# Separate release of the high and low adjacency split buffers in a two-pass graph layer kernel

A Trainium2 kernel in raw Bass, reviewed for correctness before it was run.

## The reference

~~~python
import numpy as np
import jax
import jax.numpy as jnp
def _softmax(x, axis=-1):
    return jax.nn.softmax(x, axis=axis)
def _gelu(x):
    return jax.nn.gelu(x, approximate=True)
def _silu(x):
    return jax.nn.silu(x)
def _sigmoid(x):
    return jax.nn.sigmoid(x)
def _layernorm(x, axis=-1, eps=1e-05):
    m = jnp.mean(x, axis=axis, keepdims=True)
    v = jnp.var(x, axis=axis, keepdims=True)
    return (x - m) / jnp.sqrt(v + eps)
def _scatter_add(tgt, idx, src, axis=0):
    return tgt.at[idx].add(src)
def _segment_sum(src, seg, n):
    return jax.ops.segment_sum(src, seg, n)
kernel_name = 'mk_adj_preln_d2_adj_r2_1192e4'
def setup_inputs(seed: int=0):
    np.random.seed(seed)
    _w = jnp.asarray
    def _rec_inputs():
        import jax
        import jax.numpy as jnp
        _gk = jax.random.key(seed)
        x = -8.776e-05 + 1 * jax.random.normal(jax.random.fold_in(_gk, 1), (10000, 128), jnp.float32)
        _w = (1.0 + jnp.arange(10000, dtype=jnp.float32)) ** (-0.5)
        _w = _w / _w.mean()
        _pij = jnp.clip(0.0004 * _w[:, None] * _w[None, :], 0.0, 1.0)
        _a = jax.random.uniform(jax.random.fold_in(_gk, 2), (10000, 10000)) < _pij
        _a = jnp.logical_or(_a, jnp.eye(10000, dtype=bool))
        _af = _a.astype(jnp.float32)
        _af = _af * jax.random.uniform(jax.random.fold_in(_gk, 3), (10000, 10000), jnp.float32, 0.05, 1)
        adj = _af
        return (x, adj)
    x, adj = _rec_inputs()
    def _L0_gnn_setup():
        import jax, jax.numpy as jnp
        import numpy as np
        N_USER = 10000
        N_ITEM = 10000
        HID = 128
        key = jax.random.key(seed)
        k1, k2, k3, k4, k5, k6, k7 = jax.random.split(key, 7)
        scale = 1.0 / np.sqrt(HID)
        return {'user_feat': jax.random.normal(k1, (N_USER, HID), dtype=jnp.float32), 'item_feat': jax.random.normal(k2, (N_ITEM, HID), dtype=jnp.float32), 'adj': jax.random.uniform(k3, (N_USER, N_ITEM), dtype=jnp.float32), 'W_item': jax.random.uniform(k4, (HID, HID), dtype=jnp.float32, minval=-scale, maxval=scale), 'b_item': jax.random.uniform(k5, (HID,), dtype=jnp.float32, minval=-scale, maxval=scale), 'W_user': jax.random.uniform(k6, (HID, HID), dtype=jnp.float32, minval=-scale, maxval=scale), 'b_user': jax.random.uniform(k7, (HID,), dtype=jnp.float32, minval=-scale, maxval=scale)}
    _L0_gnn_all = _L0_gnn_setup()
    _L0_gnn_in = {k: v for k, v in _L0_gnn_all.items() if k in ('item_feat', 'W_item', 'b_item', 'W_user', 'b_user')}
    del _L0_gnn_all
    def _L1_gnn_setup():
        import jax, jax.numpy as jnp
        import numpy as np
        N = 4096
        F_IN = 128
        F_OUT = 128
        key = jax.random.key(seed)
        k1, k2, k3, k4 = jax.random.split(key, 4)
        x = jax.random.normal(k1, (N, F_IN), dtype=jnp.float32)
        adj = jax.random.uniform(k2, (N, N), dtype=jnp.float32)
        bound = 1.0 / np.sqrt(F_IN)
        W = jax.random.uniform(k3, (F_OUT, F_IN), minval=-bound, maxval=bound, dtype=jnp.float32)
        b = jax.random.uniform(k4, (F_OUT,), minval=-bound, maxval=bound, dtype=jnp.float32)
        return {'x': x, 'adj': adj, 'W': W, 'b': b}
    _L1_gnn_all = _L1_gnn_setup()
    _L1_gnn_in = {k: v for k, v in _L1_gnn_all.items() if k in ('W', 'b')}
    del _L1_gnn_all
    return {'x': x, 'adj': adj, 'L0_gnn_item_feat': _L0_gnn_in['item_feat'], 'L0_gnn_W_item': _L0_gnn_in['W_item'], 'L0_gnn_b_item': _L0_gnn_in['b_item'], 'L0_gnn_W_user': _L0_gnn_in['W_user'], 'L0_gnn_b_user': _L0_gnn_in['b_user'], 'L1_gnn_W': _L1_gnn_in['W'], 'L1_gnn_b': _L1_gnn_in['b']}
def reference(x, adj, L0_gnn_item_feat, L0_gnn_W_item, L0_gnn_b_item, L0_gnn_W_user, L0_gnn_b_user, L1_gnn_W, L1_gnn_b):
    import jax
    import jax.numpy as jnp
    def _L0_gnn_ref(user_feat, item_feat, adj, W_item, b_item, W_user, b_user):
        import jax, jax.numpy as jnp
        import numpy as np
        N_USER = 10000
        N_ITEM = 10000
        HID = 128
        h = item_feat @ W_item.T + b_item
        b = user_feat @ W_user.T + b_user
        return jax.nn.relu(adj @ h + b)
    def _L1_gnn_ref(x, adj, W, b):
        import jax, jax.numpy as jnp
        import numpy as np
        N = 4096
        F_IN = 128
        F_OUT = 128
        rowsum = adj.sum(axis=1)
        d_inv_sqrt = jnp.power(rowsum, -0.5)
        d_inv_sqrt = jnp.where(jnp.isinf(d_inv_sqrt), 0.0, d_inv_sqrt)
        adj_norm = d_inv_sqrt[:, None] * adj * d_inv_sqrt[None, :]
        h = adj_norm @ x
        return h @ W.T + b
    h = jnp.maximum(_layernorm(x, axis=-1), 0.0)
    x = x + _L0_gnn_ref(h, L0_gnn_item_feat, adj, L0_gnn_W_item, L0_gnn_b_item, L0_gnn_W_user, L0_gnn_b_user)
    h = jnp.maximum(_layernorm(x, axis=-1), 0.0)
    x = x + _L1_gnn_ref(h, adj, L1_gnn_W, L1_gnn_b)
    return x
_drawn_inputs = setup_inputs
def setup_inputs(seed=0):
    import zlib
    import numpy as np
    out = dict(_drawn_inputs(seed))
    spreads = {}
    factors = {}
    for name, (base, spread) in spreads.items():
        noise = np.random.default_rng([zlib.crc32(name.encode()), seed]).standard_normal(out[name].shape)
        drawn = base * np.exp(spread * noise) if base else spread * noise
        out[name] = jnp.asarray(drawn.astype(out[name].dtype))
    for name, factor in factors.items():
        out[name] = (out[name] * factor).astype(out[name].dtype)
    return out
~~~

## The kernel before

This version passed the check below.

~~~python
import concourse.bass as bass
from concourse import mybir
N, F = 10000, 128
P = 125
C = 4
R = P * C
NB = N // R
K = N // R
HALF = K // 2
RAW, SPLIT, STAGE = 5, 2, 4
LO, HI, ONE, W = 0, F, 2 * F, 2 * F + 2
EPS = 1e-5
LINKS1, LINKS2 = 24, 1
def chunks(p, b, k):
    return (p - 1) * NB * K + b * K + k + 1
def loads(p, b, k):
    return (p - 1) * NB * K // RAW + b * (K // RAW) + k // RAW + 1
def earlier(p, b, k, d):
    if p == 1 and isinstance(b, int) and b == 0 and k < d:
        return None
    return chunks(p, b, k) - d
def features(p, k):
    return (p - 1) * K + k + 1
def gnn_kernel(nc, adj, items_t, xs, wi, wu, w, bi, bu, bl, out):
    f32, f32r = mybir.dt.float32, mybir.dt.float32r
    ALU, ACT = mybir.AluOpType, mybir.ActivationFunctionType
    x1_dram = nc.dram_tensor("x1_and_d", (NB, P, C * F + C), f32, kind="Internal").ap()
    h2_dram = nc.dram_tensor("scaled_h2", (NB, P, C * F), f32, kind="Internal").ap()
    def sb(name, shape, dt=f32):
        return nc.alloc_sbuf_tensor(name, shape, dt)
    feat = sb("feat", [128, K, C, W], f32r)
    raw = sb("raw", [128, RAW, C, R])
    a_hi = sb("a_hi", [128, SPLIT, C, R], f32r)
    a_lo = sb("a_lo", [128, SPLIT, C, R], f32r)
    item_t = sb("item_t", [128, STAGE, R])
    stage = sb("stage", [128, STAGE, C, F])
    s_nat = sb("s_nat", [128, C, W])
    first_half = sb("first_half", [128, R])
    s_t = sb("s_t", [128, R])
    x_in = sb("x_in", [128, C, F])
    h0 = sb("h0", [128, C, F])
    h0_t = sb("h0_t", [128, R])
    x1d = sb("x1d", [128, C * F + C])
    h2 = sb("h2", [128, C, F])
    h2s = sb("h2s", [128, C, F])
    x1_in = sb("x1_in", [128, C * F + C])
    tmp = sb("tmp", [128, C, F])
    res = sb("res", [128, C, F])
    wi_sb, wu_sb, w_sb = sb("wi_sb", [128, F]), sb("wu_sb", [128, F]), sb("w_sb", [128, F])
    bi_sb, bu_sb, bl_sb = sb("bi_sb", [128, F]), sb("bu_sb", [128, F]), sb("bl_sb", [128, F])
    ident = sb("ident", [128, P])
    stats = sb("stats", [128, C, 6])
    diff = sb("diff", [128, C])
    neg_mean = sb("neg_mean", [128, C])
    nonzero = sb("nonzero", [128, C])
    val = sb("val", [128, 2 * C])
    rec = sb("rec", [128, 2 * C])
    root = sb("root", [128, 2 * C])
    newt = sb("newt", [128, 2 * C])
    rs = sb("rs", [128, 2 * C])
    shift = sb("shift", [128, C])
    banks = [nc.alloc_psum_tensor(f"product{c}", [128, 512], f32) for c in range(C)]
    nat = nc.alloc_psum_tensor("nat", [128, 512], f32)
    h0_ps = nc.alloc_psum_tensor("h0_ps", [128, 512], f32)
    h1_ps = nc.alloc_psum_tensor("h1_ps", [128, 512], f32)
    def sem(name):
        return nc.alloc_semaphore(name)
    raw_loaded = [sem(f"raw_loaded{i}") for i in range(RAW)]
    item_loaded = [sem(f"item_loaded{i}") for i in range(STAGE)]
    stage_loaded = [sem(f"stage_loaded{i}") for i in range(STAGE)]
    consts_loaded = sem("consts_loaded")
    x_loaded, x1_loaded = sem("x_loaded"), sem("x1_loaded")
    h1_product, h1_ready = sem("h1_product"), sem("h1_ready")
    ones_ready, feat_hi_ready, feat_lo_ready = sem("ones_ready"), sem("feat_hi_ready"), sem("feat_lo_ready")
    a_hi_ready, a_lo_ready, chunk_used = sem("a_hi_ready"), sem("a_lo_ready"), sem("chunk_used")
    first_half_saved, s_ready = sem("first_half_saved"), sem("s_ready")
    subrow_done, subrow_saved, ident_ready = sem("subrow_done"), sem("subrow_saved"), sem("ident_ready")
    x_rec, x_root, x_norm = sem("x_rec"), sem("x_root"), sem("x_norm")
    h0_ready, h0_turned, h0_t_ready = sem("h0_ready"), sem("h0_turned"), sem("h0_t_ready")
    nat_ready = sem("nat_ready")
    x1_rec, x1_root, x1_norm = sem("x1_rec"), sem("x1_root"), sem("x1_norm")
    h2_ready, h2s_ready, res_ready = sem("h2_ready"), sem("h2s_ready"), sem("res_ready")
    x1_stored, h2_stored, out_stored = sem("x1_stored"), sem("h2_stored"), sem("out_stored")
    dve_link = sem("dve_link")
    block = nc.Block()
    with block:
        @block.sync
        def _(sp):
            def load_chunk(p, b, k):
                old = earlier(p, b, k, RAW)
                if old is not None:
                    sp.wait_ge(a_lo_ready, old)
                sp.dma_start(raw[:, k % RAW], adj[b, :, k]).then_inc(raw_loaded[k % RAW], 16)
            def load_features(p, k):
                if p == 1:
                    if k >= STAGE:
                        sp.wait_ge(h1_product, k - STAGE + 1)
                    sp.dma_start(item_t[:, k % STAGE], items_t[k]).then_inc(item_loaded[k % STAGE], 16)
                else:
                    sp.wait_ge(feat_lo_ready, features(2, k) - STAGE)
                    sp.wait_ge(h2_stored, 16 * (k + 1))
                    sp.dma_start(stage[0:P, k % STAGE], h2_dram[k]).then_inc(stage_loaded[k % STAGE], 16)
            def store_out(n):
                sp.wait_ge(res_ready, n + 1)
                sp.dma_start(out[n], res[0:P]).then_inc(out_stored, 16)
            def stream(p, b, first=False):
                if first:
                    load_features(p, 0)
                for k in range(K):
                    load_chunk(p, b, k)
                    if first and k + 1 < K:
                        load_features(p, k + 1)
                    if k == 12 and p == 2 and not first:
                        store_out(b - 1)
            for p in (1, 2):
                stream(p, 0, first=True)
                with sp.Fori(1, NB) as b:
                    stream(p, b)
            store_out(NB - 1)
            sp.wait_ge(x1_stored, 16 * NB)
            sp.wait_ge(h2_stored, 16 * NB)
            sp.wait_ge(out_stored, 16 * NB)
        @block.gpsimd
        def _(pool):
            nc.gpsimd.memset(ident[:], 0.0).then_inc(ident_ready, 1)
            nc.gpsimd.memset(feat[:, :, :, ONE:W].bitcast(f32), 1.0).then_inc(ones_ready, 1)
            pool.wait_ge(ident_ready, 1)
            nc.gpsimd.affine_select(out=ident[:], in_=ident[:], compare_op=ALU.not_equal, fill=1.0,
                                    base=0, pattern=[[-1, P]], channel_multiplier=1).then_inc(ident_ready, 1)
        @block.scalar
        def _(act):
            for dst, src in ((wi_sb, wi), (wu_sb, wu), (w_sb, w)):
                act.dma_start(dst[:], src).then_inc(consts_loaded, 16)
            for dst, src in ((bi_sb, bi), (bu_sb, bu), (bl_sb, bl)):
                act.dma_start(dst[0:P], src).then_inc(consts_loaded, 16)
            def split_features(p, k):
                if p == 1:
                    act.wait_ge(h1_ready, k + 1)
                else:
                    act.wait_ge(stage_loaded[k % STAGE], 16 * (k // STAGE + 1))
                    act.wait_ge(chunk_used, chunks(1, NB - 1, k))
                nc.scalar.activation(feat[0:P, k, :, HI:HI + F], stage[0:P, k % STAGE], ACT.Copy).then_inc(
                    feat_hi_ready, 1)
            def split_chunk(p, b, k):
                act.wait_ge(raw_loaded[k % RAW], 16 * loads(p, b, k))
                old = earlier(p, b, k, SPLIT)
                if old is not None:
                    act.wait_ge(chunk_used, old)
                nc.scalar.activation(a_hi[0:P, k % SPLIT], raw[0:P, k % RAW], ACT.Copy).then_inc(a_hi_ready, 1)
            def tail1(n, k):
                if k == 1:
                    for c in range(C):
                        if c < C - 1:
                            act.wait_ge(subrow_done, (C - 1) * n + c + 1)
                        else:
                            act.wait_ge(chunk_used, chunks(1, n, K - 1))
                        nc.scalar.activation(s_nat[0:P, c], banks[c][0:P, 0:W], ACT.Copy).then_inc(subrow_saved, 1)
                if k == 2:
                    act.wait_ge(x_rec, n + 1)
                    nc.scalar.activation(root[0:P, 0:C], rec[0:P, 0:C], ACT.Sqrt).then_inc(x_root, 1)
                if k == 4:
                    act.wait_ge(x_norm, n + 1)
                    for c in range(C):
                        last = nc.scalar.activation(h0[0:P, c], x_in[0:P, c], ACT.Relu,
                                                    scale=rs[0:P, c:c + 1], bias=shift[0:P, c:c + 1])
                    last.then_inc(h0_ready, 1)
                if k == 6:
                    act.wait_ge(h0_turned, n + 1)
                    nc.scalar.activation(h0_t[:], h0_ps[:, 0:R], ACT.Copy).then_inc(h0_t_ready, 1)
                if k == 12:
                    act.wait_ge(x1_rec, n + 1)
                    nc.scalar.activation(root[0:P], rec[0:P], ACT.Sqrt).then_inc(x1_root, 1)
                if k == 14:
                    act.wait_ge(x1_norm, n + 1)
                    for c in range(C):
                        last = nc.scalar.activation(h2[0:P, c], x1d[0:P, c * F:(c + 1) * F], ACT.Relu,
                                                    scale=rs[0:P, c:c + 1], bias=shift[0:P, c:c + 1])
                    last.then_inc(h2_ready, 1)
                    act.dma_start(x1_dram[n], x1d[0:P]).then_inc(x1_stored, 16)
                if k == 15:
                    act.wait_ge(h2_ready, n + 1)
                    for c in range(C):
                        last = nc.scalar.activation(h2s[0:P, c], h2[0:P, c], ACT.Copy,
                                                    scale=x1d[0:P, C * F + c:C * F + c + 1])
                    last.then_inc(h2s_ready, 1)
                if k == 16:
                    act.wait_ge(h2s_ready, n + 1)
                    act.dma_start(h2_dram[n], h2s[0:P]).then_inc(h2_stored, 16)
                if k == K - 1:
                    act.wait_ge(h2_stored, 16 * (n + 1))
            def load_rows(p, b, first):
                if p == 1:
                    if not first:
                        act.wait_ge(x1_norm, b)
                    act.dma_start(x_in[0:P], xs[b]).then_inc(x_loaded, 16)
                else:
                    if first:
                        act.wait_ge(x1_stored, 16 * (NB - 1))
                    else:
                        act.wait_ge(res_ready, b)
                    act.dma_start(x1_in[0:P], x1_dram[b]).then_inc(x1_loaded, 16)
            def stream(p, b, first=False):
                if first:
                    split_features(p, 0)
                for k in range(K):
                    split_chunk(p, b, k)
                    if first and k + 1 < K:
                        split_features(p, k + 1)
                    if k == HALF and p == 2:
                        act.wait_ge(chunk_used, chunks(p, b, HALF - 1))
                        if not first:
                            act.wait_ge(s_ready, b)
                        nc.scalar.activation(first_half[:], banks[0][:, 0:R], ACT.Copy).then_inc(first_half_saved, 1)
                    if p == 1 and not first:
                        tail1(b - 1, k)
                    if p == 2 and first:
                        tail1(NB - 1, k)
                    if k == 16:
                        load_rows(p, b, first)
            for p in (1, 2):
                stream(p, 0, first=True)
                with act.Fori(1, NB) as b:
                    stream(p, b)
        @block.vector
        def _(dve):
            def add_bias(k):
                dve.wait_ge(h1_product, k + 1)
                if k >= STAGE:
                    dve.wait_ge(feat_lo_ready, k - STAGE + 1)
                nc.vector.tensor_tensor(stage[0:P, k % STAGE], h1_ps[0:P].rearrange("p (c f) -> p c f", c=C),
                                        bi_sb[0:P].unsqueeze(1).to_broadcast([P, C, F]), ALU.add).then_inc(
                    h1_ready, 1)
            def split_features(p, k):
                dve.wait_ge(feat_hi_ready, features(p, k))
                nc.vector.tensor_tensor(feat[0:P, k, :, LO:LO + F], stage[0:P, k % STAGE],
                                        feat[0:P, k, :, HI:HI + F].bitcast(f32), ALU.subtract).then_inc(
                    feat_lo_ready, 1)
            def split_chunk(p, b, k):
                dve.wait_ge(a_hi_ready, chunks(p, b, k))
                nc.vector.tensor_tensor(a_lo[0:P, k % SPLIT], raw[0:P, k % RAW], a_hi[0:P, k % SPLIT].bitcast(f32),
                                        ALU.subtract).then_inc(a_lo_ready, 1)
            links = [0, 0]
            def link(ins):
                links[1] += 1
                ins.then_inc(dve_link, 1)
                dve.wait_ge(dve_link, links[0] + links[1])
            def norm_stats(src):
                for c in range(C):
                    ins = nc.vector.bn_stats(stats[0:P, c], src[c])
                link(ins)
                even, odd = stats[0:P, :, 0:3], stats[0:P, :, 3:6]
                nc.vector.tensor_tensor(diff[0:P], even[:, :, 1], odd[:, :, 1], ALU.subtract)
                nc.vector.tensor_tensor(neg_mean[0:P], even[:, :, 1], odd[:, :, 1], ALU.add)
                link(nc.vector.tensor_tensor(val[0:P, 0:C], even[:, :, 2], odd[:, :, 2], ALU.add))
                nc.vector.tensor_tensor(diff[0:P], diff[0:P], diff[0:P], ALU.mult)
                nc.vector.tensor_scalar(neg_mean[0:P], neg_mean[0:P], -0.5, None, ALU.mult)
                link(nc.vector.tensor_scalar(val[0:P, 0:C], val[0:P, 0:C], 1.0 / F, EPS, ALU.mult, ALU.add))
                link(nc.vector.scalar_tensor_tensor(val[0:P, 0:C], diff[0:P], 0.25, val[0:P, 0:C], ALU.mult, ALU.add))
            def newton(width):
                link(nc.vector.tensor_tensor(newt[0:P, 0:width], root[0:P, 0:width], root[0:P, 0:width], ALU.mult))
                link(nc.vector.tensor_tensor(newt[0:P, 0:width], newt[0:P, 0:width], val[0:P, 0:width], ALU.mult))
                link(nc.vector.tensor_scalar(newt[0:P, 0:width], newt[0:P, 0:width], -0.5, 1.5, ALU.mult, ALU.add))
                link(nc.vector.tensor_tensor(rs[0:P, 0:width], root[0:P, 0:width], newt[0:P, 0:width], ALU.mult))
            def tail1(n, k):
                links[0] = n * LINKS1
                if k == 0:
                    links[1] = 0
                if k == 1:
                    dve.wait_ge(x_loaded, 16 * (n + 1))
                    norm_stats([x_in[0:P, c] for c in range(C)])
                    nc.vector.reciprocal(rec[0:P, 0:C], val[0:P, 0:C]).then_inc(x_rec, 1)
                if k == 3:
                    dve.wait_ge(x_root, n + 1)
                    newton(C)
                    nc.vector.tensor_tensor(shift[0:P], neg_mean[0:P], rs[0:P, 0:C], ALU.mult).then_inc(x_norm, 1)
                if k == 9:
                    dve.wait_ge(subrow_saved, C * (n + 1))
                    dve.wait_ge(h0_ready, n + 1)
                    link(nc.vector.tensor_tensor(tmp[0:P], s_nat[0:P, :, HI:HI + F], s_nat[0:P, :, LO:LO + F], ALU.add))
                    dve.wait_ge(nat_ready, n + 1)
                    link(nc.vector.tensor_tensor(tmp[0:P], nat[0:P].rearrange("p (c f) -> p c f", c=C), tmp[0:P],
                                                 ALU.add))
                    link(nc.vector.tensor_tensor(tmp[0:P], tmp[0:P], bu_sb[0:P].unsqueeze(1).to_broadcast([P, C, F]),
                                                 ALU.add))
                    link(nc.vector.scalar_tensor_tensor(
                        x1d[0:P, 0:C * F], tmp[0:P].rearrange("p c f -> p (c f)"), 0.0,
                        x_in[0:P].rearrange("p c f -> p (c f)"), ALU.max, ALU.add))
                if k == 11:
                    norm_stats([x1d[0:P, c * F:(c + 1) * F] for c in range(C)])
                    link(nc.vector.tensor_scalar(nonzero[0:P], s_nat[0:P, :, ONE], 0.0, None, ALU.is_equal))
                    link(nc.vector.tensor_tensor(val[0:P, C:2 * C], s_nat[0:P, :, ONE], nonzero[0:P], ALU.add))
                    nc.vector.reciprocal(rec[0:P], val[0:P]).then_inc(x1_rec, 1)
                    link(nc.vector.tensor_scalar(nonzero[0:P], nonzero[0:P], -1.0, 1.0, ALU.mult, ALU.add))
                if k == 13:
                    dve.wait_ge(x1_root, n + 1)
                    newton(2 * C)
                    link(nc.vector.tensor_tensor(x1d[0:P, C * F:], rs[0:P, C:2 * C], nonzero[0:P], ALU.mult))
                    nc.vector.tensor_tensor(shift[0:P], neg_mean[0:P], rs[0:P, 0:C], ALU.mult).then_inc(x1_norm, 1)
                if k == K - 1:
                    dve.wait_ge(x1_stored, 16 * (n + 1))
                    dve.wait_ge(h2s_ready, n + 1)
                    assert links[1] == LINKS1, links
            def tail2(n, k):
                links[0] = NB * LINKS1 + n * LINKS2
                if k == 0:
                    links[1] = 0
                    dve.wait_ge(chunk_used, chunks(2, n, K - 1))
                    dve.wait_ge(first_half_saved, n + 1)
                    nc.vector.tensor_tensor(s_t[:], banks[1][:, 0:R], first_half[:], ALU.add).then_inc(s_ready, 1)
                if k == 1:
                    dve.wait_ge(x1_loaded, 16 * (n + 1))
                    link(nc.vector.tensor_tensor(tmp[0:P], x1_in[0:P, 0:C * F].rearrange("p (c f) -> p c f", c=C),
                                                 bl_sb[0:P].unsqueeze(1).to_broadcast([P, C, F]), ALU.add))
                if k == 5:
                    dve.wait_ge(nat_ready, NB + n + 1)
                    for c in range(C):
                        ins = nc.vector.scalar_tensor_tensor(
                            res[0:P, c], nat[0:P, c * F:(c + 1) * F], x1_in[0:P, C * F + c:C * F + c + 1],
                            tmp[0:P, c], ALU.mult, ALU.add)
                    ins.then_inc(res_ready, 1)
                if k == K - 1:
                    dve.wait_ge(out_stored, 16 * (n + 1))
                    assert links[1] == LINKS2, links
            def stream(p, b, first=False):
                if first:
                    if p == 1:
                        add_bias(0)
                    split_features(p, 0)
                for k in range(K):
                    if first and p == 1 and k + 1 < K:
                        add_bias(k + 1)
                    split_chunk(p, b, k)
                    if first and k + 1 < K:
                        split_features(p, k + 1)
                    if p == 1 and not first:
                        tail1(b - 1, k)
                    if p == 2 and first:
                        tail1(NB - 1, k)
                    if p == 2 and not first:
                        tail2(b - 1, k)
            dve.wait_ge(consts_loaded, 16 * 6)
            for p in (1, 2):
                stream(p, 0, first=True)
                with dve.Fori(1, NB) as b:
                    stream(p, b)
            for k in range(K):
                tail2(NB - 1, k)
        @block.tensor
        def _(pe):
            def item_product(k):
                pe.wait_ge(item_loaded[k % STAGE], 16 * (k // STAGE + 1))
                if k >= 1:
                    pe.wait_ge(h1_ready, k)
                for c in range(C):
                    last = nc.tensor.matmul(h1_ps[0:P, c * F:(c + 1) * F], item_t[:, k % STAGE, c * P:(c + 1) * P],
                                            wi_sb[:], start=True, stop=True)
                last.then_inc(h1_product, 1)
            def rows_by_tile(b, k, c, part, at):
                opens, closes = k == 0 and part is a_hi, k == K - 1 and part is a_lo
                for t in range(C):
                    last = nc.tensor.matmul(banks[c][0:P, at:W], part[0:P, k % SPLIT, t, c * P:(c + 1) * P],
                                            feat[0:P, k, t, at:W], start=opens and t == 0, stop=closes and t == C - 1)
                return last
            def multiply1(b, k, first):
                if first:
                    pe.wait_ge(feat_lo_ready, k + 1)
                pe.wait_ge(a_hi_ready, chunks(1, b, k))
                if k < K - 1:
                    for c in range(C):
                        if k == 0 and not first:
                            pe.wait_ge(subrow_saved, C * (b - 1) + c + 1)
                        rows_by_tile(b, k, c, a_hi, LO)
                    pe.wait_ge(a_lo_ready, chunks(1, b, k))
                    for c in range(C):
                        last = rows_by_tile(b, k, c, a_lo, HI)
                    last.then_inc(chunk_used, 1)
                else:
                    pe.wait_ge(a_lo_ready, chunks(1, b, k))
                    for c in range(C):
                        rows_by_tile(b, k, c, a_hi, LO)
                        rows_by_tile(b, k, c, a_lo, HI).then_inc(subrow_done if c < C - 1 else chunk_used, 1)
            def multiply2(b, k, first):
                bank = banks[0 if k < HALF else 1][:, 0:R]
                opens, closes = k % HALF == 0, k % HALF == HALF - 1
                if k == 0 and first:
                    pe.wait_ge(subrow_saved, C * NB)
                if k == 0 and not first:
                    pe.wait_ge(first_half_saved, b)
                if k == HALF and not first:
                    pe.wait_ge(s_ready, b)
                if first:
                    pe.wait_ge(feat_lo_ready, features(2, k))
                pe.wait_ge(a_hi_ready, chunks(2, b, k))
                for t in range(C):
                    for at in (LO, HI):
                        nc.tensor.matmul(bank, feat[0:P, k, t, at:at + F], a_hi[0:P, k % SPLIT, t],
                                         start=opens and t == 0 and at == LO, stop=False)
                pe.wait_ge(a_lo_ready, chunks(2, b, k))
                for t in range(C):
                    last = nc.tensor.matmul(bank, feat[0:P, k, t, HI:HI + F], a_lo[0:P, k % SPLIT, t], start=False,
                                            stop=closes and t == C - 1)
                last.then_inc(chunk_used, 1)
            def tail1(n, k):
                if k == 5:
                    pe.wait_ge(h0_ready, n + 1)
                    for c in range(C):
                        last = nc.tensor.transpose(h0_ps[:, c * P:(c + 1) * P], h0[0:P, c], ident[0:P, 0:P])
                    last.then_inc(h0_turned, 1)
                if k == 7:
                    pe.wait_ge(h0_t_ready, n + 1)
                    for c in range(C):
                        last = nc.tensor.matmul(nat[0:P, c * F:(c + 1) * F], h0_t[:, c * P:(c + 1) * P], wu_sb[:],
                                                start=True, stop=True)
                    last.then_inc(nat_ready, 1)
            def tail2(n, k):
                if k == 2:
                    pe.wait_ge(s_ready, n + 1)
                    for c in range(C):
                        last = nc.tensor.matmul(nat[0:P, c * F:(c + 1) * F], s_t[:, c * P:(c + 1) * P], w_sb[:],
                                                start=True, stop=True)
                    last.then_inc(nat_ready, 1)
            def stream(p, b, first=False):
                if first and p == 1:
                    item_product(0)
                for k in range(K):
                    if first and p == 1 and k + 1 < K:
                        item_product(k + 1)
                    (multiply1 if p == 1 else multiply2)(b, k, first)
                    if p == 1 and not first:
                        tail1(b - 1, k)
                    if p == 2 and first:
                        tail1(NB - 1, k)
                    if p == 2 and not first:
                        tail2(b - 1, k)
            pe.wait_ge(consts_loaded, 16 * 6)
            pe.wait_ge(ident_ready, 2)
            pe.wait_ge(ones_ready, 1)
            for p in (1, 2):
                stream(p, 0, first=True)
                with pe.Fori(1, NB) as b:
                    stream(p, b)
            for k in range(K):
                tail2(NB - 1, k)
def kernel(x, adj, L0_gnn_item_feat, L0_gnn_W_item, L0_gnn_b_item, L0_gnn_W_user, L0_gnn_b_user, L1_gnn_W, L1_gnn_b):
    import numpy as np
    import concourse.bacc as bacc
    from concourse.bass_utils import run_bass_kernel_spmd
    def rows(a):
        return np.ascontiguousarray(np.asarray(a).reshape(NB, C, P, F).transpose(0, 2, 1, 3))
    a = np.asarray(adj).reshape(NB, R, K, C, P)
    blocks = np.zeros((NB, 128, K, C, R), a.dtype)
    for b in range(NB):
        blocks[b, :P] = a[b].transpose(3, 1, 2, 0)
    items_t = np.ascontiguousarray(np.asarray(L0_gnn_item_feat).reshape(K, R, F).transpose(0, 2, 1))
    arrays = {
        "adj": blocks, "items_t": items_t, "xs": rows(x),
        "wi": np.ascontiguousarray(np.asarray(L0_gnn_W_item).T),
        "wu": np.ascontiguousarray(np.asarray(L0_gnn_W_user).T),
        "w": np.ascontiguousarray(np.asarray(L1_gnn_W).T),
        "bi": np.ascontiguousarray(np.broadcast_to(np.asarray(L0_gnn_b_item), (P, F))),
        "bu": np.ascontiguousarray(np.broadcast_to(np.asarray(L0_gnn_b_user), (P, F))),
        "bl": np.ascontiguousarray(np.broadcast_to(np.asarray(L1_gnn_b), (P, F))),
    }
    nc = bacc.Bacc("TRN2", target_bir_lowering=False, num_devices=1)
    ins = [nc.dram_tensor(n, v.shape, mybir.dt.float32, kind="ExternalInput").ap() for n, v in arrays.items()]
    out = nc.dram_tensor("out", (NB, P, C, F), mybir.dt.float32, kind="ExternalOutput").ap()
    gnn_kernel(nc, *ins, out)
    got = run_bass_kernel_spmd(nc, [arrays], core_ids=[0]).results[0]["out"]
    return np.ascontiguousarray(np.asarray(got).reshape(NB, P, C, F).transpose(0, 2, 1, 3)).reshape(N, F)
~~~

## The change

Each adjacency chunk is split by ScalarE into a rounded part `a_hi` and by VectorE into a remainder `a_lo`, and TensorE multiplies by both. Until now ScalarE waited for the whole chunk, remainder products included, before refilling its `a_hi` slot. The change adds a semaphore `a_hi_used`, raised by the last `a_hi` product of a chunk, so that ScalarE can refill the slot while TensorE still works on `a_lo`. VectorE takes over the wait on `chunk_used` for the `a_lo` slot, and ScalarE also waits on `a_lo_ready`, because VectorE reads `a_hi` too.

~~~diff
--- before.py
+++ after.py
@@ -71,9 +71,10 @@
     consts_loaded = sem("consts_loaded")
     x_loaded, x1_loaded = sem("x_loaded"), sem("x1_loaded")
     h1_product, h1_ready = sem("h1_product"), sem("h1_ready")
     ones_ready, feat_hi_ready, feat_lo_ready = sem("ones_ready"), sem("feat_hi_ready"), sem("feat_lo_ready")
-    a_hi_ready, a_lo_ready, chunk_used = sem("a_hi_ready"), sem("a_lo_ready"), sem("chunk_used")
+    a_hi_ready, a_lo_ready = sem("a_hi_ready"), sem("a_lo_ready")
+    a_hi_used, chunk_used = sem("a_hi_used"), sem("chunk_used")
     first_half_saved, s_ready = sem("first_half_saved"), sem("s_ready")
     subrow_done, subrow_saved, ident_ready = sem("subrow_done"), sem("subrow_saved"), sem("ident_ready")
     x_rec, x_root, x_norm = sem("x_rec"), sem("x_root"), sem("x_norm")
     h0_ready, h0_turned, h0_t_ready = sem("h0_ready"), sem("h0_turned"), sem("h0_t_ready")
@@ -144,9 +145,10 @@
             def split_chunk(p, b, k):
                 act.wait_ge(raw_loaded[k % RAW], 16 * loads(p, b, k))
                 old = earlier(p, b, k, SPLIT)
                 if old is not None:
-                    act.wait_ge(chunk_used, old)
+                    act.wait_ge(a_hi_used, old)
+                    act.wait_ge(a_lo_ready, old)
                 nc.scalar.activation(a_hi[0:P, k % SPLIT], raw[0:P, k % RAW], ACT.Copy).then_inc(a_hi_ready, 1)
             def tail1(n, k):
                 if k == 1:
                     for c in range(C):
@@ -236,8 +238,11 @@
                                         feat[0:P, k, :, HI:HI + F].bitcast(f32), ALU.subtract).then_inc(
                     feat_lo_ready, 1)
             def split_chunk(p, b, k):
                 dve.wait_ge(a_hi_ready, chunks(p, b, k))
+                old = earlier(p, b, k, SPLIT)
+                if old is not None:
+                    dve.wait_ge(chunk_used, old)
                 nc.vector.tensor_tensor(a_lo[0:P, k % SPLIT], raw[0:P, k % RAW], a_hi[0:P, k % SPLIT].bitcast(f32),
                                         ALU.subtract).then_inc(a_lo_ready, 1)
             links = [0, 0]
             def link(ins):
@@ -368,17 +373,20 @@
                 if k < K - 1:
                     for c in range(C):
                         if k == 0 and not first:
                             pe.wait_ge(subrow_saved, C * (b - 1) + c + 1)
-                        rows_by_tile(b, k, c, a_hi, LO)
+                        last = rows_by_tile(b, k, c, a_hi, LO)
+                    last.then_inc(a_hi_used, 1)
                     pe.wait_ge(a_lo_ready, chunks(1, b, k))
                     for c in range(C):
                         last = rows_by_tile(b, k, c, a_lo, HI)
                     last.then_inc(chunk_used, 1)
                 else:
                     pe.wait_ge(a_lo_ready, chunks(1, b, k))
                     for c in range(C):
-                        rows_by_tile(b, k, c, a_hi, LO)
+                        last = rows_by_tile(b, k, c, a_hi, LO)
+                        if c == C - 1:
+                            last.then_inc(a_hi_used, 1)
                         rows_by_tile(b, k, c, a_lo, HI).then_inc(subrow_done if c < C - 1 else chunk_used, 1)
             def multiply2(b, k, first):
                 bank = banks[0 if k < HALF else 1][:, 0:R]
                 opens, closes = k % HALF == 0, k % HALF == HALF - 1
@@ -392,10 +400,11 @@
                     pe.wait_ge(feat_lo_ready, features(2, k))
                 pe.wait_ge(a_hi_ready, chunks(2, b, k))
                 for t in range(C):
                     for at in (LO, HI):
-                        nc.tensor.matmul(bank, feat[0:P, k, t, at:at + F], a_hi[0:P, k % SPLIT, t],
-                                         start=opens and t == 0 and at == LO, stop=False)
+                        last = nc.tensor.matmul(bank, feat[0:P, k, t, at:at + F], a_hi[0:P, k % SPLIT, t],
+                                                start=opens and t == 0 and at == LO, stop=False)
+                last.then_inc(a_hi_used, 1)
                 pe.wait_ge(a_lo_ready, chunks(2, b, k))
                 for t in range(C):
                     last = nc.tensor.matmul(bank, feat[0:P, k, t, HI:HI + F], a_lo[0:P, k % SPLIT, t], start=False,
                                             stop=closes and t == C - 1)
~~~

## The check

The check is the build for the chip, then a run in the instruction-level simulator with its race detector on. The run must end, and the outputs must be finite and agree with the reference within bounds. The ways it can end:

A. it passes
B. a data race: two accesses to the same memory (SBUF, PSUM or DRAM) that nothing orders, a PSUM bank conflict among them
C. a semaphore race: a wait that different increments can meet, or an increment or clear that is not ordered with a wait and can change what the wait sees
D. deadlock or hang: instructions wait on each other for ever, whether the build finds the cycle, the simulator stops, or the run times out
E. NaN or inf turns up in an output or on the way
F. wrong values: finite, but they differ from the reference by more than the check allows
G. a read of memory that was never written or still holds another tile's data, or an access out of bounds
H. the build refuses the kernel: no space, an operand or instruction that the hardware rules do not allow, or a check of the builder such as low-precision accumulation
I. the chip stops the program with an error

## The review, before the run

**`a_hi`, two slots (highest risk).** ScalarE writes it; TensorE and VectorE read it. Chunk k refills the slot of chunk k-2.
- TensorE's reads are covered by `act.wait_ge(a_hi_used, old)`.
- VectorE's read in the subtraction is covered by `act.wait_ge(a_lo_ready, old)`. Without that second wait there would be a race, since `a_hi_used` says nothing about VectorE.
- The write-after-write is closed too, because TensorE waited on `a_hi_ready` for chunk k-2.

**`a_lo`, two slots.** VectorE used to inherit `chunk_used` through `a_hi_ready`. That path is gone, and `dve.wait_ge(chunk_used, old)` replaces it before the write. VectorE's knowledge at that point equals what it had before.

**Counts of `a_hi_used`.** There must be one increment per chunk.
- `multiply1` with k < 19 increments after the loop over c, on c = 3, t = 3.
- With k = 19 only `c == C - 1` increments.
- `multiply2` increments once, after the t and `at` loops.
- Pass 1 therefore ends at 400 and pass 2 at 800.
- At `split_chunk(2, 0, 0)`, `old` is 401 - 2 = 399, which is chunk (1, 19, 18).
- At block 0 of pass 1 with k < 2, `earlier` returns None on both engines.

TensorE is the only incrementer. The Trainium skill's TensorE page says matmuls complete in program order, so one increment on the last `a_hi` product covers the earlier ones.

**`raw`, five slots.** SP waits `a_lo_ready` for chunk k-5. VectorE's subtraction waits on `a_hi_ready`, so both readers are finished. ScalarE running further ahead does not change this.

**Orderings ScalarE used to get from `chunk_used`.** This is the place that deserves the least trust, because ScalarE now knows less about TensorE.
- Bank reads in `tail1` at k = 1: previously `split_chunk(b, 1)` waited for all of chunk (b-1, 19). Now it can pass while the c = 3 `a_lo` products are still running. The copies have their own waits: `subrow_done` at 3n + c + 1 for c < 3, and `chunk_used` for c = 3. Each c has its own PSUM bank, so reading bank 0 while TensorE writes bank 3 is no collision.
- `first_half`: explicit wait on `chunks(p, b, HALF - 1)`, plus `s_ready`.
- `feat` rewrite in pass 2: explicit `chunk_used` at `chunks(1, NB - 1, k)`. VectorE's low half follows through `feat_hi_ready`.
- `h0`: `h0_turned`. `h0_t`: `nat_ready`, then VectorE, then `x1_rec`. `s_nat`: the previous `x1_norm`. `x_in`: `x1_norm`, which follows `h0_ready`.
- `h2s` is protected by `h2_stored`. `x1d` is protected by VectorE's waits on `x1_stored` and `h2s_ready`.

**Writes back into PSUM.** TensorE still waits on `subrow_saved`, `first_half_saved` and `s_ready` before opening a bank again. `nat`, `h0_ps` and `h1_ps` keep their chains.

**Deadlock.** In the old program, `chunk_used(k-2)` implied both `a_hi_used(k-2)` and `a_lo_ready(k-2)`. Likewise `a_hi_ready(k)` implied VectorE's new wait. Every old execution order therefore satisfies the new waits. No semaphore is cleared and all waits are `wait_ge`, so no cycle can appear. Block entry checks out: `split_chunk(b, 1)` needs only chunk (b-1, 19), which TensorE finishes before it waits on `subrow_saved`.

**Semaphore races.** `a_lo_ready`, `a_hi_used` and `chunk_used` each have one in-order incrementing engine. The largest wait on these three is 800 or below. One more semaphore stays within the 256 on the core, of which some are reserved.

**Build and numerics.** No shape, dtype, start/stop flag or operand changes, and SBUF and PSUM allocations are the same. No instruction gets two increments. `old` is an expression of the loop variable, of the kind already used in waits. The products and their accumulation order are unchanged.

A 94%, B 2.5%, C 0.8%, D 0.8%, E 0.2%, F 0.5%, G 0.3%, H 0.7%, I 0.2%.

Forecast: A.

## The result

The version passed the check.

## Which parts matter

Each of these was run through the same check:

- the change without its part at lines 148 to 148 (from `act.wait_ge(chunk_used, old)`) of the kernel before: passed the check
- the change without its part at lines 396 to 397 (from `nc.tensor.matmul(bank, feat[0:P, k, t, at:at + F], a_hi[0:P, k % SPLIT`) of the kernel before: deadlocked ("DeadlockException: Deadlock detected! / simulate(): machine quiescent with 29 timeline(s) still parked — deadlock: /   core 0 I-1674: parked on SemWait { wait: SyncWait { sync_type: semaphore, id: 121, ant_name: Some("a_hi_ready"), wait_mode: sem_ge_imm, wait_value: Some(403), wait_reg: None }, receive_overhead_ns: 11 }")

## Why

**The `a_hi` slot.** ScalarE writes `a_hi[0:P, k % SPLIT]`, and both TensorE and VectorE read it. For chunk number m, the refill now waits on two semaphores, each for m - 2: `act.wait_ge(a_hi_used, old)` covers TensorE's products and `act.wait_ge(a_lo_ready, old)` covers VectorE's subtraction. With the first wait alone, nothing would cover VectorE's read at many chunks, for example k = 18 of pass 1 (not run).

The run that kept `act.wait_ge(chunk_used, old)` in place of both waits passed. That fits: the last `a_lo` product of a chunk follows its last `a_hi` product on TensorE, and it follows the wait on `a_lo_ready`. The old wait therefore implies both new ones. The pair is a looser form of it, not a repair.

**The `a_lo` slot.** VectorE used to learn that `a_lo` was free through `a_hi_ready`, because ScalarE had waited on `chunk_used`. In the full change `a_hi_ready` no longer promises that the last `a_lo` products of chunk m - 2 are done. `dve.wait_ge(chunk_used, old)` before the subtraction closes that gap. Without it, VectorE could overwrite `a_lo` while TensorE still multiplies by it (not run).

**The count of `a_hi_used`.** Each chunk must raise it once.
- In `multiply1` the increment follows the loop over `c` for k < 19. For k = 19 it sits under `if c == C - 1`. Pass 1 gives 20 × 20 = 400.
- In `multiply2` there is one `last.then_inc(a_hi_used, 1)` after the `t` and `at` loops, which brings the total to 800.

The run without the `multiply2` part shows what this increment carries. The count then stops at 400. In pass 2, block 0, ScalarE's chunks 401 and 402 need 399 and 400 and go through. Chunk 403, which is k = 2, needs 401.

In code order the increments for 401 and 402 would have come from `multiply2` at k = 0 and k = 1, both ahead of k = 2. TensorE can run those two trips, but they no longer raise `a_hi_used`. ScalarE therefore waits for an increment that no engine will make, and `a_hi_ready` stays at 402.

The two waits for 403 come later in the chain, in VectorE's `split_chunk(2, 0, 2)` and TensorE's `multiply2(0, 2)`. The message shows one of them, parked on `a_hi_ready` with `wait_value: Some(403)`. It does not say which engine that was.

**PSUM banks at a block's end.** ScalarE can now reach `tail1` at k = 1 while the `a_lo` products for c = 3 still run. Its bank copies do not rely on `split_chunk`. They wait on `subrow_done` for c < 3 and on `chunk_used` for c = 3, and each c has a bank of its own. The `first_half` copy and the rewrite of `feat` in pass 2 also name `chunk_used` themselves. A copy of the c = 3 bank that had relied on the wait in `split_chunk` would have lost its ordering.

**No new cycle.** Any order of work that met the old waits also meets the new ones, and the semaphores only count upwards. Products, operands and accumulation order are unchanged, so the numbers are too.

**Not settled.** No run removed either new ScalarE wait alone, the VectorE wait, or the increments in `multiply1`. Those consequences are read from the code. No run gives a time, so any gain in speed is unmeasured.

## On a chip

The simulator pass leaves open whether one increment on the last `a_hi` product covers the earlier ones on silicon; the Trainium skill's TensorE page supports this, stating that matmuls complete in program order. That ScalarE's bank copies stay clear of TensorE's last products rests on the code, which gives each `c` its own bank and its own wait. Speed on a chip, and how a chip rounds the `f32r` parts, rest on nothing shown.

## The review in hindsight

The forecast was right. The deciding step was treating the removed wait as a bundle of promises: the review listed orderings that ScalarE "used to get from `chunk_used`" and named a wait, or a chain of waits, for each one on its list. It did the same for VectorE: "That path is gone, and `dve.wait_ge(chunk_used, old)` replaces it before the write."

The argument that `chunk_used(k-2)` implies both `a_hi_used(k-2)` and `a_lo_ready(k-2)` agrees with the run that kept the old ScalarE wait and passed. The figure of 400 in "Pass 1 therefore ends at 400 and pass 2 at 800" agrees with the other run, which does not test the 800. With pass 2's increments gone, 400 is enough up to chunk 402, and the reported wait is for 403.

The review's reasons for needing the second ScalarE wait and the VectorE wait are sound from the code, except that at k = 19 of pass 1 `a_hi_used` does follow a wait on `a_lo_ready`; neither run tests the two waits one at a time.

## What to carry to other kernels

When one completion semaphore is split into an earlier and a later one, list everything the old wait promised, including what other engines learned from it at second hand, and find a line for each promise. Count the new semaphore's increments on every path that consumes a chunk: here pass 1 alone supplied 400, and leaving out pass 2's increment deadlocked the run, with the reported wait at chunk 403. A part that can go back to the old, stricter wait and still pass is a loosening, so that pass does not test the new waits one by one.
